# A change to a kernel

A Trainium2 kernel in raw Bass. Each change is traced through the code before it is run; then its result is given, and at the end why.

## The inputs

From the reference program:

~~~python
kernel_name = 'mk_lm_tower_d1_tok_ids768_r4_d7879d'
~~~

The reference program's inputs, by name, type and shape:

~~~text
x: int32 [8, 256]
L0_tok_emb_table: float32 [50257, 64]
L0_tok_spos0: float32 [3, 64]
L0_tok_spos1: float32 [3, 64]
L0_attn_gamma_in: float32 [192]
L0_attn_beta_in: float32 [192]
L0_attn_W_in: float32 [192, 768]
L0_attn_conv_w: float32 [384, 3]
L0_attn_conv_b: float32 [384]
L0_attn_x_proj_w: float32 [2, 384, 44]
L0_attn_dt_w: float32 [2, 12, 384]
L0_attn_dt_b: float32 [2, 384]
L0_attn_A_log: float32 [2, 384, 16]
L0_attn_D_skip: float32 [2, 384]
L0_attn_merge_w: float32 [2]
L0_attn_gamma_out: float32 [384]
L0_attn_beta_out: float32 [384]
L0_attn_W_out: float32 [384, 192]
L0_ffn_router_w: float32 [8, 192]
L0_ffn_probe_w: float32 [24, 192]
L0_ffn_router_emb: float32 [8, 24]
L0_ffn_fatigue: float32 [8]
L0_ffn_energy: float32 [8]
L0_ffn_w_fast1: float32 [8, 192, 768]
L0_ffn_w_slow1: float32 [8, 192, 768]
L0_ffn_h_fast1: float32 [8, 192, 768]
L0_ffn_m_gate1: float32 [8]
L0_ffn_b1: float32 [8, 768]
L0_ffn_w_fast2: float32 [8, 768, 192]
L0_ffn_w_slow2: float32 [8, 768, 192]
L0_ffn_h_fast2: float32 [8, 768, 192]
L0_ffn_m_gate2: float32 [8]
L0_ffn_b2: float32 [8, 192]
~~~

## The kernel

This version passes the check below. Parts that the changes do not touch are left out, as marked.

~~~python
import concourse.bass as bass
from concourse import mybir
from contextlib import ExitStack
FP32 = mybir.dt.float32
BF16 = mybir.dt.bfloat16
I32 = mybir.dt.int32
U32 = mybir.dt.uint32
ALU = mybir.AluOpType
ACT = mybir.ActivationFunctionType
AX = mybir.AxisListType
P = 128
BATCH, SEQ = 8, 256
TOK = BATCH * SEQ
TILES = TOK // P
SUB = 64
NPOS = 3
C = 192
KT, KC = 2, C // 2
DI = 384
DB = DI // P
NS = 16
RANK = 12
GT = 512
NG = TOK // GT
TG = GT // P
SG = GT // SEQ
PAIR = 2
UG = 2 * (NS // PAIR)
NU = NG * UG
# ... lines 30 to 35 stand in the diff
SP = 3
DR = 24
RC = E + DR + 1 + E
EPS = 1e-5
CH_CONV, CH_CB, CH_DTB, CH_ALOG, CH_D = 0, 3, 4, 6, 38
# ... lines 41 to 47 stand in the diff
GATE_W = 2 * TG * DI
SKEW, LINE = 6, 16
DTU_AT = 37856
class Steps:
    def __init__(self, eng, sem, base=0):
        self.eng, self.sem, self.base, self.n = eng, sem, base, 0
    def __call__(self, ins):
# ... lines 55 to 61 left out
def build(nc, tok, emb, spos, pos, chan, w_in, gb_in, xproj, dt_w, gb_out, w_out, merge, w_route, emb_t,
          energy, fatigue, gates12, b1, b2, wf1, ws1, hf1, wf2, ws2, hf2, gates_dram, b_rows, x_rows, y_rows, out):
    ctx = ExitStack()
    with ctx:
        def sb(name, shape, dt=FP32):
            return ctx.enter_context(nc.sbuf_tensor(name, shape, dt))
        def sem(name):
            return ctx.enter_context(nc.semaphore(name))
# ... lines 70 to 75 left out
        gb_in_sb = sb("gb_in_sb", [KC, KT, 2])
        merge_sb = sb("merge_sb", [P, 2])
        row_scale = sb("row_scale", [P, 1])
        w_route_sb = sb("w_route_sb", [KC, KT, RC])
# ... lines 80 to 82 left out
        mg_sb = sb("mg_sb", [P, 2, E])
        b2_sb = sb("b2_sb", [E, C])
# ... lines 85 to 91 left out
        before = sb("before", [P, P])
# ... lines 93 to 99 left out
        ln_in = sb("ln_in", [P, TILES, C])
        ln_flat = ln_in[:].rearrange("p a b -> p (a b)")
        resid = sb("resid", [P, TILES, C])
# ... lines 103 to 105 left out
        mv2 = sb("mv2", [P, TILES, 2])
        rs2 = sb("rs2", [P, TILES])
# ... lines 108 to 118 left out
        ARENA = 44032
        arena = sb("arena", [P, ARENA])
        used = [0]
        def cut(shape, dt=FP32, parts=P):
            n = 1
            for s in shape:
                n *= s
            words = n if dt != BF16 else n // 2
            assert used[0] + words <= ARENA, used[0]
            v = arena[0:parts, used[0]:used[0] + words]
            used[0] += words
            if dt != FP32:
                v = v.bitcast(dt)
            if len(shape) == 2:
                v = v.rearrange("p (a b) -> p a b", b=shape[1])
            if len(shape) == 3:
                v = v.rearrange("p (a b c) -> p a b c", b=shape[1], c=shape[2])
            if len(shape) == 4:
                v = v.rearrange("p (a b c d) -> p a b c d", b=shape[1], c=shape[2], d=shape[3])
            return v
        u_all = [cut([DB, GT]) for _ in range(NG)]
        y_all = [m.rearrange("p a b -> p (a b)").rearrange("p (t d) -> p t d", d=DI) for m in u_all]
        used[0] += SKEW
        temps = used[0]
        dt_all = [[cut([DB, GT]) for _ in range(2)] for _ in range(NG)]
        used[0] += LINE - SKEW
        bt = cut([TILES, 2 * NS])
        fronts = used[0]
        used[0] += SKEW
        c_bc = [None] + [cut([PAIR, GT]) for _ in range(C_BUFS - 1)]
        used[0] += LINE - SKEW
        decay = [[cut([PAIR, GT]) for _ in range(DB)] for _ in range(2)]
        state = [cut([PAIR, GT]) for _ in range(STATES)]
        x_t = [cut([TG, DI]) for _ in range(2)]
        b_diag = [cut([TG, P]) for _ in range(2)]
        dtu_t = [[ln_flat[:, TG * DI * d:TG * DI * (d + 1)].rearrange("p (t c) -> p t c", t=TG) for d in range(2)],
                 [cut([TG, DI]) for _ in range(2)]]
        used[0] = max(used[0], DTU_AT)
# ... lines 157 to 163 stand in the diff
        sz = [cut([TG, DI]) for _ in range(2)]
        gate_in = [cut([2, TG, DI]) for _ in range(2)]
        used[0] = fronts
        w_in_sb = cut([KT, 2 * DI], parts=KC)
        pos_sb = cut([2, C])
        spos_sb = cut([2, NPOS, SUB])
        w_probe = cut([C], parts=DR)
        w_x = cut([DB, P])
        dt_w_sb = cut([DI], parts=64)
        gb_out_sb = cut([2, DI])
        after_params = used[0]
# ... lines 175 to 181 left out
        mix = [cut([HT, SUB]) for _ in range(2)]
        used[0] = after_params
        lb = [cut([GT]) for _ in range(2)]
        sp_pos, sp_e, sp_w = zip(*[[cut([DB, GT]) for _ in range(3)] for _ in range(SP)])
        assert used[0] <= dtu_at, (used[0], dtu_at)
        used[0] -= 3 * DB * GT
        xn = [cut([TG, C]) for _ in range(2)]
        xn_t = [cut([KT, GT], parts=KC) for _ in range(2)]
        used[0] = 0
        slot_rows = cut([SLOTS, C])
        slot_flat = slot_rows.rearrange("p a b -> p (a b)")
        HOT_B, HOT_A = TOP * TILES * P // 2, TOP * TILES * SLOTS
        PART = TOP * TILES // 4
        hot_b = slot_flat[:, 0:HOT_B].bitcast(BF16).rearrange("p (a b) -> p a b", b=P)
        hot_a = slot_flat[:, HOT_B:HOT_B + HOT_A].bitcast(BF16).rearrange("p (a h b) -> p a h b", b=SLOTS, h=2)
        is_slot = slot_flat[:, HOT_B + HOT_A:HOT_B + 2 * HOT_A].rearrange("p (a b) -> p a b", b=SLOTS)
        w1_at = used[0]
# ... lines 199 to 206 stand in the diff
        routed = cut([TILES, RC])
        w_out_sb = cut([DB, C])
        rt = {n: cut([TILES, E]) for n in ("a", "b", "logit", "top", "hot0", "hot1", "gate", "f")}
        rt_i = cut([TILES, E], U32)
        rt_sq = cut([TILES, DR])
        tables = used[0]
        rt_1 = {n: sb("rt1_" + n, [P, TILES]) for n in ("n2", "n", "m", "r", "tp", "d", "e", "s", "g0", "g1")}
        w2_flat = w2.rearrange("p a b c -> p (a b c)")
        w1_all = w1.rearrange("p e a b -> p (e a b)")
        def y_back(g):
# ... lines 217 to 229 stand in the diff
        H_BANKS = (0, 4)
        gate_t = ln_flat[0:E, 0:TOK]
        by_et = [ln_flat[:, TOK + E * TILES * i:TOK + E * TILES * (i + 1)] for i in range(8)]
        tot, run_tot, offs, not_first = (m.rearrange("p (e t) -> p e t", e=E) for m in by_et[0:4])
        full, hots, *picked = (m.rearrange("p (t e) -> p t e", e=E) for m in by_et[4:8])
        used[0] = tables
        B2_BANKS, B2_AT = (3, 4, 5, 6, 7, 0, 1, 2), P
        where_f, slot_f, place_f = (cut([TOP, TILES]) for _ in range(3))
        where_i, slot_i, place_i = (cut([TOP, TILES], I32) for _ in range(3))
        past = cut([SLOTS, E], parts=1)
        past_n = cut([SLOTS], parts=1)
        slot_expert = cut([SLOTS], I32, parts=1)
        cnt_i, cnt_s = (cut([E], I32) for _ in range(2))
        n_slots, end_slot, base_row = (cut([E]) for _ in range(3))
        held = cut([SLOTS])
        empty = cut([SLOTS])
        empty_s = cut([SLOTS])
# ... lines 247 to 252 stand in the diff
        s_tok = sem("tokens_loaded")
        s_front = sem("front_loaded")
        s_par = sem("params_loaded")
        s_rows = [sem("rows_gathered_0"), sem("rows_gathered_1")]
        s_ln_in = sem("layer_norm_variance_ready")
        s_rstd_in = sem("layer_norm_rstd_ready")
# ... lines 259 to 296 left out
        s_gate_ld = [sem(f"gate_terms_loaded_{i}") for i in range(4)]
# ... lines 298 to 315 left out
        s_yn = sem("y_normed")
        s_yt_ps = sem("y_transposed")
        s_yt = sem("y_t_ready")
        s_o_ps = sem("out_product")
        s_xg = sem("x_g_ready")
        s_xg_ps = sem("x_g_transposed")
# ... lines 322 to 324 left out
        s_nrm = sem("norms_summed")
        s_nrm_r = sem("norms_rooted")
        s_gd = sem("gate_difference_ready")
        s_ge = sem("gate_exp_ready")
        s_gate = sem("gates_ready")
        s_gt_ps = sem("gates_transposed")
# ... lines 331 to 345 stand in the diff
        s_held = sem("held_product")
        s_src = sem("source_rows_ready")
        s_dst = sem("slot_tables_ready")
        s_gather = sem("slot_gather_done")
        s_slot_in = sem("slots_gathered")
        s_one = sem("bias_ones_ready")
# ... lines 352 to 371 left out
        def unit_of(u):
            g, r = divmod(u, UG)
            return g, r // 2, r % 2
        def alone(eng):
            eng.sem_inc(s_passed, 1)
        block = ctx.enter_context(nc.Block())
        @block.sync
        def _(sp):
            sp.dma_start(tok_sb[:], tok).then_inc(s_tok, 16)
            sp.dma_start(spos_sb.rearrange("p a b c -> p (a b c)"), spos.to_broadcast([P, 2 * NPOS * SUB])).then_inc(s_front, 16)
            sp.dma_start(pos_sb, pos).then_inc(s_front, 16)
            sp.wait_ge(s_setup_v, 1)
            loads = [(chan_sb[:], chan), (w_in_sb, w_in), (gb_in_sb[:], gb_in),
                     (dt_w_sb[0:RANK, :], dt_w[0]), (dt_w_sb[32:32 + RANK, :], dt_w[1]),
                     (merge_sb[:], merge.to_broadcast([P, 2])),
                     (gb_out_sb.rearrange("p a b -> p (a b)"), gb_out.to_broadcast([P, 2 * DI]))]
            for d in range(2):
                loads.append((row_scale[64 + NS * d:64 + NS * (d + 1), :], merge[:, d:d + 1].to_broadcast([NS, 1])))
                for at, first, n in ((32 * d, 0, RANK), (64 + NS * d, RANK, NS), (96 + NS * d, RANK + NS, NS)):
                    loads.append((w_x[:, :, at:at + n], xproj[:, d, :, first:first + n]))
            loads += [(w_route_sb[:, :, 0:E + DR], w_route), (emb_t_sb[:], emb_t[0:DR, 0:E]), (w_probe, emb_t[0:DR, E:E + C]),
                      (energy_sb[:], energy.to_broadcast([P, E])), (fatigue_sb[:], fatigue.to_broadcast([P, E])),
                      (mg_sb[:].rearrange("p a b -> p (a b)"), gates12.to_broadcast([P, 2 * E])),
                      (b2_sb[:], b2)]
            assert len(loads) == PAR_LOADS, len(loads)
            for dst, src in loads:
                sp.dma_start(dst, src).then_inc(s_par, 16)
            for g in range(NG):
                sp.wait_ge(s_gate_in, g + 1)
                sp.dma_start(gates_dram[g], gate_in[g % 2].rearrange("p a b c -> p (a b c)")).then_inc(s_gate_st[g % 2], 16)
            for g in range(NG):
                sp.wait_ge(s_lb, g + 1)
                for d in range(2):
                    sp.dma_start(c_rows[d, NS * g:NS * (g + 1), :], lb[g % 2][96 + NS * d:96 + NS * (d + 1), :]).then_inc(s_c_st[g % 2], 16)
            def load_c(u):
                g, pair, d = unit_of(u)
                first = NS * g + PAIR * pair
                sp.dma_start(c_bc[u % C_BUFS].rearrange("p n t -> p (n t)"),
                             c_rows[d, first:first + PAIR, :].rearrange("(o n) t -> o (n t)", o=1).to_broadcast([P, PAIR * GT])).then_inc(s_c_ld[u % C_BUFS], 16)
            for i in range(2):
                sp.wait_ge(s_c_st[i], 32 * NG // 2)
# ... lines 413 to 430 stand in the diff
                sp.dma_start(y_back(g), y_rows[TOP * GT * g:TOP * GT * (g + 1), :].rearrange("(t p k) c -> p t (k c)", p=P, k=TOP)).then_inc(s_back[g], 16)
            for g in range(NG):
                sp.wait_ge(s_final, g + 1)
                sp.dma_start(out[GT * g:GT * (g + 1), :].rearrange("(t p) c -> p t c", p=P), resid[:, TG * g:TG * (g + 1), :]).then_inc(s_store, 16)
            sp.wait_ge(s_store, 16 * NG)
        @block.gpsimd
        def _(pool):
            g_ = nc.gpsimd
            st = Steps(pool, p_step)
            pool.wait_ge(s_tok, 16)
            for t in range(TILES):
                g_.indirect_dma_start(out=rows[:, t, :], out_offset=None, in_=emb,
                                      in_offset=bass.IndirectOffsetOnAxis(ap=tok_sb[:, t:t + 1].bitcast(U32), axis=0)).then_inc(s_rows[t // HT], 16)
            st(g_.memset(ident[:], 0.0))
            st.wait()
            g_.affine_select(out=ident[:], in_=ident[:], compare_op=ALU.not_equal, fill=1.0, base=0,
                             pattern=[[-1, P]], channel_multiplier=1).then_inc(s_ident, 1)
            st(g_.memset(before[:], 1.0))
            st(g_.iota(iota_i[:], pattern=[[1, E]], base=0, channel_multiplier=0))
            st(g_.iota(iota_pi[:], pattern=[[1, P]], base=0, channel_multiplier=0))
            st(g_.iota(row_ii[:], pattern=[[1, TOP], [TOP * P, TILES]], base=1, channel_multiplier=TOP))
            st(g_.iota(spare_i[:], pattern=[[P, SLOTS]], base=TOP * TOK + 1, channel_multiplier=1))
            st.wait()
            g_.affine_select(out=before[:], in_=before[:], compare_op=ALU.is_ge, fill=0.0, base=-1,
# ... lines 455 to 459 left out
            for k in range(NPOS):
                o = dst if k == 0 else mix[1]
                st.then(g_.tensor_tensor(o, spos_sb[:, 1:2, k, :].to_broadcast([P, HT, SUB]),
                                         sel_w[:, half, 1, k:k + 1].to_broadcast([P, HT, SUB]), ALU.mult))
                if k:
                    ins = g_.tensor_tensor(dst, dst, mix[1], ALU.add)
# ... lines 466 to 469 left out
            for h in range(2):
                half = slice(HT * h, HT * (h + 1))
                pool.wait_ge(s_lnin, h + 1)
                g_.tensor_tensor(resid[:, half, :], resid[:, half, :], ln_in[:, half, :], ALU.add).then_inc(s_res, 1)
            pool.wait_ge(s_par, 16 * PAR_LOADS)
            for g in range(NG):
# ... lines 476 to 478 left out
                for i in range(2):
                    last = g_.tensor_tensor(gate_in[g % 2][:, i], sz[g % 2], gb_out_sb[:, i:i + 1, :].to_broadcast([P, TG, DI]), ALU.mult)
                last.then_inc(s_gate_in, 1)
            for n in range(2 * NG):
                pool.wait_ge(s_c, n + 1)
                g_.tensor_tensor(sp_pos[n % SP], sp_pos[n % SP], sp_w[n % SP], ALU.subtract).then_inc(s_rc, 1)
# ... lines 485 to 490 stand in the diff
                if blk == 0 and r in (4, 9) and g + 1 < NG:
# ... lines 492 to 545 stand in the diff
                g_.indirect_dma_start(out=y_rows, out_offset=bass.IndirectOffsetOnAxis(ap=dst_row[:, s:s + 1].bitcast(U32), axis=0),
                                      in_=slot_rows[:, s, :], in_offset=None).then_inc(s_scatter, 16)
            pool.wait_ge(s_scatter, 16 * SLOTS)
        @block.vector
        def _(dve):
            v = nc.vector
            st = Steps(dve, v_step)
# ... lines 553 to 571 left out
            def select(h):
# ... lines 573 to 576 left out
                v.tensor_tensor(sel_d[:, half], six, sel_m[:, half].unsqueeze(3).to_broadcast([P, HT, 2, NPOS]), ALU.subtract).then_inc(s_sel_d, 1)
# ... lines 578 to 592 left out
            def embed(h):
                half = slice(HT * h, HT * (h + 1))
                dve.wait_ge(s_cp, h + 1)
                st.then(v.scalar_tensor_tensor(
                    resid[:, half, :].rearrange("p (b t) c -> p b (t c)", t=2), ln_in[:, half, :].rearrange("p (b t) c -> p b (t c)", t=2),
                    float(C) ** 0.5, pos_sb.rearrange("p t c -> p (t c)").unsqueeze(1).to_broadcast([P, BATCH // 2, 2 * C]),
                    ALU.mult, ALU.add))
                moments(lambda t: resid[:, HT * h + t, :], HT * h, HT, mv, s_ln)
            def norm_twice(h):
# ... lines 602 to 605 left out
                v.tensor_tensor(mv2[:, half, 1], mv[:, half, 1], nt1[:, half], ALU.mult).then_inc(s_ln_in, 1)
                for t in range(HT * h, HT * (h + 1)):
                    last = v.tensor_scalar(ln_in[:, t, :], resid[:, t, :], mv[:, t, 0:1], rs[:, t:t + 1], ALU.subtract, ALU.mult)
# ... lines 609 to 611 left out
                newton(HT * h, HT, mv2, rs2)
            def norm_in(g):
                if g >= 2:
                    dve.wait_ge(s_xn_ps, g - 1)
                for t in range(TG):
                    i = g * TG + t
                    last = v.tensor_scalar(xn[g % 2][:, t, :], ln_in[:, i, :], rs2[:, i:i + 1], None, ALU.mult)
                last.then_inc(s_xn, 1)
            def constants():
# ... lines 621 to 632 left out
                st(v.tensor_tensor(row_hi[:], row_id[:], row_lo[:], ALU.subtract))
# ... lines 634 to 670 left out
            def correction(n):
# ... lines 672 to 674 left out
                v.scalar_tensor_tensor(w, w, -1.0, e, ALU.add, ALU.subtract).then_inc(s_c, 1)
# ... lines 676 to 685 left out
            for n in range(2 * NG):
                correction(n)
                if n == 0:
                    dve.wait_ge(s_rset, 1)
                    st.then(v.tensor_copy(gain_1[:], ps[:, 1, 0:E]))
                    v.tensor_copy(w_route_sb[:, :, E + DR + 1:RC], ps[0:KC, 1, E:(1 + KT) * E].rearrange("p (k e) -> p k e", k=KT)).then_inc(s_wr, 1)
# ... lines 692 to 699 left out
            def scan(i):
                u, blk = divmod(i, DB)
# ... lines 702 to 718 left out
            def keep_dtu_t(g, d, t):
                n = 8 * g + TG * d + t
                dve.wait_ge(s_dtu_ps, n + 1)
                v.tensor_copy(dtu_t[g % 2][d][:, t, :], ps[:, T_BANK, 0:DI]).then_inc(s_dtu_t, 1)
            for g in range(NG):
                for r in range(UG):
                    for blk in range(DB):
                        scan(IG * g + DB * r + blk)
                        if blk == 1 and g + 1 < NG and 6 <= r < 6 + 2 * TG:
                            keep_dtu_t(g + 1, *divmod(r - 6, TG))
# ... lines 729 to 733 left out
            def gate_y(g):
                dve.wait_ge(s_gate_ld[g], 16)
                for t in range(TG):
                    i = TG * g + t
                    st(v.scalar_tensor_tensor(y_all[g][:, t, :], y_all[g][:, t, :], mv[:, i, 0:1], gate_back[g][:, 0, t, :],
                                              ALU.subtract, ALU.mult))
                st.wait()
                for t in range(TG):
                    i = TG * g + t
                    last = v.scalar_tensor_tensor(y_all[g][:, t, :], y_all[g][:, t, :], rs[:, i:i + 1], gate_back[g][:, 1, t, :],
                                                  ALU.mult, ALU.add)
                last.then_inc(s_yn, 1)
            def add_layer(g):
                dve.wait_ge(s_o_ps, g + 1)
                part = resid[:, TG * g:TG * (g + 1), :]
                v.tensor_tensor(part.rearrange("p (a b) c -> p a (b c)", b=2), part.rearrange("p (a b) c -> p a (b c)", b=2),
                                ps[:, 3:5, 0:2 * C], ALU.add).then_inc(s_added, 1)
                dve.wait_ge(s_added, g + 1)
                moments(lambda t: resid[:, TG * g + t, :], TG * g, TG, mv2, s_ln2)
# ... lines 753 to 764 stand in the diff
            gate_y(0)
            keep_y(NG - 1)
            moments_y(NG - 1)
            for g in range(NG):
                if g + 1 == NG - 1:
                    dve.wait_ge(s_rstd_y, 2)
                    newton(TG * (NG - 1), TG, mv, rs)
                if g + 1 < NG:
# ... lines 773 to 780 stand in the diff
            st.wait()
            dve.sem_inc(s_nrm_r, 1)
            dve.wait_ge(s_nrm_r, 3)
            st(v.tensor_scalar(rt_1["m"][:], rt_1["n"][:], 1e-12, None, ALU.max))
            st(v.tensor_scalar(gain_r[:], gain[:], 1e-12, None, ALU.max))
            st.wait()
            st(v.reciprocal(rt_1["r"][:], rt_1["m"][:]))
            st(v.reciprocal(gain_1[:], gain_r[:]))
            st(v.tensor_scalar(rt_1["tp"][:], routed[:, :, E + DR], 0.02 / C, None, ALU.mult))
            st(v.tensor_scalar(gain_p[:], gain[:], 1.0, None, ALU.add))
            st(v.tensor_tensor(bias_e[:], energy_sb[:], fatigue_sb[:], ALU.subtract))
# ... lines 792 to 809 left out
            v.tensor_tensor(rt_1["d"][:], rt["top"][:, :, 1], rt["top"][:, :, 0], ALU.subtract).then_inc(s_gd, 1)
# ... lines 811 to 835 left out
            st.then(v.tensor_tensor(base_row, end_slot, n_slots, ALU.subtract))
            st(v.tensor_scalar(base_row, base_row, float(P), None, ALU.mult))
            st.then(v.tensor_tensor(offs, run_tot, tot, ALU.subtract))
# ... lines 839 to 841 left out
            dve.sem_inc(s_counted, 1)
# ... lines 843 to 857 left out
            for h, part in enumerate((row_hi, row_lo)):
                st(v.tensor_tensor(hot_a[:, :, h, :], is_slot, each(part[:], SLOTS), ALU.mult))
            st.wait()
            for part in range(4):
                turn = slice(PART * part, PART * (part + 1))
# ... lines 863 to 872 left out
            for i in range(2):
                last = v.memset(slot_x_t[i][KC:KC + 1, KT - 1, :], 1.0)
            last.then_inc(s_one, 1)
            for first, bank, n in ((5, 0, 3), (0, 3, 5)):
                part = resid[:, 2 * first:2 * (first + n), :].rearrange("p (a b) c -> p a (b c)", b=2)
                last = v.tensor_tensor(part, part, ps[:, bank:bank + n, B2_AT:B2_AT + 2 * C], ALU.add)
# ... lines 879 to 885 left out
            def keep(s):
                dve.wait_ge(s_o2, s + 2)
                row = slot_rows[:, bass.ds(s, 1), :].rearrange("p a c -> p (a c)") if not isinstance(s, int) else slot_rows[:, s, :]
                v.tensor_copy(row, ps[:, 3, 0:C]).then_inc(s_y, 1)
            dve.sem_inc(s_y, 1)
# ... lines 891 to 896 left out
            for g in range(NG):
# ... lines 898 to 900 left out
                if g:
                    tiles = slice(TG * g, TG * (g + 1))
                    for t in range(TG):
                        i = g * TG + t
                        st(v.scalar_tensor_tensor(resid[:, i, :], y_back(g)[:, t, 0:C], rt_1["g0"][:, i:i + 1], resid[:, i, :], ALU.mult, ALU.add))
                    dve.wait_ge(s_scaled, g)
                    st.wait()
                    v.tensor_tensor(resid[:, tiles, :], resid[:, tiles, :], y_back(g)[:, :, C:2 * C], ALU.add).then_inc(s_final, 1)
                    continue
                for k in range(TOP):
                    for t in range(TG):
                        i = g * TG + t
                        last = v.scalar_tensor_tensor(resid[:, i, :], y_back(g)[:, t, C * k:C * k + C], rt_1[f"g{k}"][:, i:i + 1],
                                                      resid[:, i, :], ALU.mult, ALU.add)
# ... lines 915 to 920 left out
        def _(act):
# ... lines 922 to 924 left out
            def rstd(t0, n, m, root, ready, k, done):
                act.wait_ge(ready, k)
                st.then(a.activation(nt2[:, t0:t0 + n], m[:, t0:t0 + n, 1], ACT.Ln, bias=eps_sb[:]))
                a.activation(root[:, t0:t0 + n], nt2[:, t0:t0 + n], ACT.Exp, scale=-0.5).then_inc(done, 1)
            act.wait_ge(s_setup_v, 1)
            def select_exp(h):
# ... lines 931 to 933 left out
                a.activation(ln_in[:, half, 0:SUB], rows[:, half], ACT.Copy).then_inc(s_cp, 1)
            def norm_roots(h):
                rstd(HT * h, HT, mv, rs, s_ln, h + 1, s_rstd)
                rstd(HT * h, HT, mv2, rs2, s_ln_in, h + 1, s_rstd_in)
# ... lines 938 to 941 left out
            def keep_xn_t(g):
# ... lines 943 to 945 left out
                for k in range(KT):
                    a.activation(xn_t[g % 2][:, k, :], ps[0:KC, k, :], ACT.Identity, scale=gb_in_sb[:, k, 0:1],
# ... lines 948 to 952 left out
            for g in range(NG):
# ... lines 954 to 957 left out
                for t in range(TG):
                    n = TG * g + t
                    act.wait_ge(s_z, n + 1)
                    a.activation(sz[g % 2][:, t, :], ps[:, 5 + n % 3, 0:DI], ACT.Silu).then_inc(s_sz, 1)
# ... lines 962 to 964 left out
            def keep_lb(g):
# ... lines 966 to 968 left out
                a.activation(lb[g % 2], ps[:, 0, :], ACT.Copy, scale=row_scale[:]).then_inc(s_lb, 1)
            def keep_bt(g):
                act.wait_ge(s_bt_ps, g + 1)
                a.activation(bt[:, TG * g:TG * (g + 1), :], ps[:, 1, 0:TG * 2 * NS].rearrange("p (t n) -> p t n", t=TG), ACT.Copy).then_inc(s_bt, 1)
            a.preload_act_table_set("natural_log_exp_and_others")
            keep_lb(0)
            for g in range(NG):
                for d in range(2):
# ... lines 977 to 994 left out
                    a.activation(sp_e[n % SP], dt, ACT.Exp, scale=-1.0).then_inc(s_e, 1)
# ... lines 996 to 1001 left out
            def keep_first_dtu_t(d):
                act.wait_ge(s_dtu_ps, TG * (d + 1))
                for t in range(TG):
                    at = DT_BANK * GT + DB * GT * d + DI * t
                    a.activation(dtu_t[0][d][:, t, :], ps[:].rearrange("p a b -> p (a b)")[:, at:at + DI], ACT.Copy).then_inc(s_dtu_t, 1)
            def scale_x(u):
# ... lines 1008 to 1011 left out
                for t in range(TG):
                    col = NS * d + PAIR * pair
                    a.activation(x_t[u % 2][:, t, :], dtu_t[g % 2][d][:, t, :], ACT.Copy, scale=bt[:, TG * g + t, col:col + 1])
                for t in range(TG):
                    col = NS * d + PAIR * pair + 1
                    last = a.activation(b_diag[u % 2][:, t, :], ident[:], ACT.Copy, scale=bt[:, TG * g + t, col:col + 1])
                last.then_inc(s_x_t, 1)
            def exps(u):
                g, pair, d = unit_of(u)
                lo, hi = (1, SEQ) if d == 0 else (0, SEQ - 1)
                for blk in range(DB):
                    if u >= 2:
                        act.wait_ge(s_scan, DB * (u - 2) + blk + 1)
                    out_a = decay[d][blk].rearrange("p n (s t) -> p n s t", t=SEQ)
                    src = dt_all[g][d][:, blk, :].rearrange("p (s t) -> p s t", t=SEQ)
                    for n in range(PAIR):
# ... lines 1028 to 1033 stand in the diff
            keep_first_dtu_t(0)
            act.wait_ge(s_dt, 2 * NG)
            for i in range(2):
                act.wait_ge(s_c_st[i], 32 * NG // 2)
            for d in range(2):
                for blk in range(DB):
                    edge = decay[d][blk].rearrange("p n (s t) -> p n s t", t=SEQ)[:, :, :, 0 if d == 0 else SEQ - 1]
                    last = a.activation(edge, zeros[:], ACT.Copy)
            last.then_inc(s_edge, 1)
            act.wait_ge(s_bt, NG)
            scale_x(0)
            keep_first_dtu_t(1)
            act.wait_ge(s_edge, 1)
            for u in range(NU):
                g, r = divmod(u, UG)
# ... lines 1049 to 1074 stand in the diff
                a.activation(x_g_t[g % 2], ps[0:KC, 5:5 + KT, :], ACT.Copy).then_inc(s_xg_t, 1)
            def keep_routed(g):
# ... lines 1077 to 1092 stand in the diff
                if g == NG - 1:
                    act.wait_ge(s_wr, 1)
                    a.activation(gain[:], gain_1[:], ACT.Sqrt).then_inc(s_nrm_r, 1)
                elif g:
                    route(g - 1)
                if g:
                    keep_routed(g - 1)
            route(NG - 1)
            keep_routed(NG - 1)
# ... lines 1102 to 1122 stand in the diff
                    act.wait_ge(s_xt_ps, s - 1)
                a.activation(x_cur[half], slot_rows[:, bass.ds(s, 1), :].rearrange("p a c -> p (a c)"), ACT.Copy).then_inc(s_xc, 1)
            def keep_x_t(s, half):
                act.wait_ge(s_xt_ps, s + 1)
                if not isinstance(s, int) or s >= 2:
                    act.wait_ge(s_h_ps, s - 1)
                a.activation(slot_x_t[half][0:KC], ps[0:KC, 2, 0:KT * P].rearrange("p (k t) -> p k t", t=P), ACT.Copy).then_inc(s_xt, 1)
            def copy_w(s, half):
                e = a.value_load(slot_expert[0:1, bass.ds(s, 1)], min_val=0, max_val=E - 1)
                act.wait_ge(s_w1, e + 1)
                if not isinstance(s, int) or s >= 2:
                    act.wait_ge(s_h_ps, s - 1)
                a.activation(w1_cur[half].rearrange("p a b -> p (a b)"), w1_all[:, bass.ds(e * (KT * H), KT * H)], ACT.Copy).then_inc(s_wc, 1)
# ... lines 1136 to 1159 left out
            for g in range(1, NG):
                act.wait_ge(s_back[g], 16)
                for t in range(TG):
                    y = y_back(g)[:, t, C:2 * C]
                    last = a.activation(y, y, ACT.Copy, scale=rt_1["g1"][:, TG * g + t:TG * g + t + 1])
                last.then_inc(s_scaled, 1)
        @block.tensor
        def _(pe):
            t_ = nc.tensor
            mm = t_.matmul
            def transpose(o, src, parts, start=True, at=0):
                return mm(o, src, ident[at:at + parts, at:at + parts], start=start, stop=True, is_transpose=True, skip_group_check=True)
            pe.wait_ge(s_ident, 1)
            pe.wait_ge(s_par, 16 * (PAR_LOADS))
            def norm_transposes(g):
                pe.wait_ge(s_xn, g + 1)
                for t in range(TG):
                    for k in range(KT):
                        last = transpose(ps[0:KC, k, P * t:P * t + P], xn[g % 2][:, t, KC * k:KC * k + KC], P)
                last.then_inc(s_xn_ps, 1)
            norm_transposes(0)
            for g in range(NG):
                x = xn_t[g % 2]
                pe.wait_ge(s_xn_t, KT * (g + 1))
                for blk in range(DB):
                    if g:
                        pe.wait_ge(s_conv, DB * (g - 1) + blk + 1)
                    for k in range(KT):
                        last = mm(ps[:, 2 + blk, :], w_in_sb[:, k, P * blk:P * blk + P], x[:, k, :], start=k == 0, stop=k == KT - 1)
# ... lines 1189 to 1191 left out
                for t in range(TG):
# ... lines 1193 to 1195 left out
                    for k in range(KT):
                        last = mm(ps[:, 5 + n % 3, 0:DI], x[:, k, P * t:P * t + P], w_in_sb[:, k, DI:2 * DI], start=k == 0, stop=k == KT - 1)
# ... lines 1198 to 1210 left out
            for k in range(KT):
                last = mm(ps[0:KC, 1, (1 + k) * E:(2 + k) * E], w_probe[:, KC * k:KC * k + KC], emb_t_sb[:], start=True, stop=True)
# ... lines 1213 to 1230 left out
            def dtu_transposes(g, d, t, at):
                for blk in range(DB):
                    c = at + P * blk
                    last = transpose(ps[:, c // GT, c % GT:c % GT + P], dtu[:, blk, P * t:P * t + P], P)
                last.then_inc(s_dtu_ps, 1)
            for d in range(2):
                pe.wait_ge(s_dtu, d + 1)
                pe.wait_ge(s_pos, DB * (2 * NG - 1 + d))
                for t in range(TG):
                    dtu_transposes(0, d, t, DT_BANK * GT + DB * GT * d + DI * t)
            def x_blocks_of(i):
                u, blk = divmod(i, DB)
                g, _, d = unit_of(u)
# ... lines 1244 to 1255 left out
            def add(i):
                g, k = divmod(i, IG)
# ... lines 1258 to 1261 left out
                for n in range(PAIR):
                    for t in range(TG):
                        c = t * DB + blk
                        first = k == 0 and n == 0 and (t == 0 or c // 4 != (c - DB) // 4)
                        last = transpose(y_ps[:, P * c:P * c + P], state[i % STATES][:, n, P * t:P * t + P], P, start=first)
# ... lines 1267 to 1278 left out
            for i in range(ITEMS + LAG):
# ... lines 1280 to 1283 left out
                if i < ITEMS and i % DB == DB - 1:
                    g, r = divmod(i // DB, UG)
                    if 2 <= r < 2 + TG:
                        skip_term(g, r - 2)
                    if g + 1 < NG and 5 <= r < 5 + 2 * TG:
                        d, t = divmod(r - 5, TG)
                        pe.wait_ge(s_dtu, 2 * (g + 1) + d + 1)
                        pe.wait_ge(s_dtu_t, 8 * (g + 1) + r - 5)
                        dtu_transposes(g + 1, d, t, T_BANK * GT)
# ... lines 1293 to 1295 left out
            def y_transposes(g):
                pe.wait_ge(s_yn, g + 1)
# ... lines 1298 to 1303 left out
            def out_product(g):
# ... lines 1305 to 1307 left out
                for t in range(TG):
                    for blk in range(DB):
                        last = mm(ps[:, 3 + t // 2, C * (t % 2):C * (t % 2) + C], y_t[g % 2][:, blk, P * t:P * t + P], w_out_sb[:, blk, :],
                                  start=blk == 0, stop=blk == DB - 1)
                last.then_inc(s_o_ps, 1)
            def route(g):
                pe.wait_ge(s_xg, g + 1)
                if g:
# ... lines 1316 to 1322 stand in the diff
                    pe.wait_ge(s_r, g)
                for t in range(TG):
                    for k in range(KT):
                        last = mm(ps[:, 7, P * t:P * t + RC], x_g_t[g % 2][:, k, P * t:P * t + P], w_route_sb[:, k, :],
                                  start=k == 0, stop=k == KT - 1)
                last.then_inc(s_r_ps, 1)
# ... lines 1329 to 1341 left out
            for part in range(4):
                for t in range(TG):
                    last = transpose(ps[0:E, 3 + part, P * t:P * t + P], rt["gate"][:, TG * part + t, :], P)
# ... lines 1345 to 1347 left out
            for i in range(TILES):
                bank = B2_BANKS[i // 2]
                mm(ps[:, bank, B2_AT + C * (i % 2):B2_AT + C * (i % 2 + 1)], gate_t[:, P * i:P * i + P], b2_sb[:], start=True, stop=True,
# ... lines 1351 to 1357 left out
            w2_all = w2.rearrange("p e a b -> p (e a b)")
            def expert_of(s):
                return t_.value_load(slot_expert[0:1, bass.ds(s, 1)], min_val=0, max_val=E - 1)
            def x_transposes(s, half):
                pe.wait_ge(s_xc, s + 1)
                for k in range(KT):
                    last = transpose(ps[0:KC, 2, P * k:P * k + P], x_cur[half][:, KC * k:KC * k + KC], P)
                last.then_inc(s_xt_ps, 1)
            def first_product(s, half):
# ... lines 1367 to 1370 left out
                for j in range(HB):
                    for k in range(KT):
                        last = mm(ps[:, H_BANKS[half] + j // 3, P * (j % 3):P * (j % 3) + P], w1_cur[half][0:KC + k, k, P * j:P * j + P],
                                  slot_x_t[half][0:KC + k, k, :], start=k == 0, stop=k == KT - 1)
                last.then_inc(s_h_ps, 1)
            def second_product(s, half, e):
                pe.wait_ge(s_w2, e + 1)
                pe.wait_ge(s_h, s + 1)
                pe.wait_ge(s_y, s + 1)
                for j in range(HB):
                    last = mm(ps[:, 3, 0:C], h_t[half][:, j, :], w2_all[:, bass.ds(e * (HB * C) + j * C, C)], start=j == 0, stop=j == HB - 1)
# ... lines 1382 to 1385 left out
            pe.sem_inc(s_o2, 1)
# ... lines 1387 to 1400 left out
def _positions():
    import numpy as np
    depth = C // 2
# ... lines 1404 to 1407 left out
    return np.ascontiguousarray(table.reshape(SEQ // P, P, C).transpose(1, 0, 2))
def kernel(**inputs):
# ... lines 1410 to 1417 left out
    chan = np.concatenate([a["attn_conv_w"], a["attn_conv_b"][:, None], a["attn_dt_b"].T,
                           a["attn_A_log"].transpose(1, 0, 2).reshape(DI, 2 * NS), a["attn_D_skip"].T], axis=1)
    arrays = {
# ... lines 1421 to 1425 left out
        "w_in": per_channel(a["attn_W_in"], KT),
        "gb_in": per_channel(np.stack([a["attn_gamma_in"], a["attn_beta_in"]], axis=1), KT),
# ... lines 1428 to 1432 left out
        "w_route": per_channel(np.concatenate([a["ffn_router_w"].T, a["ffn_probe_w"].T], axis=1), KT),
# ... lines 1434 to 1437 left out
        "b1": a["ffn_b1"].reshape(1, E, H),
        "b2": a["ffn_b2"],
        "wf1": per_expert(a["ffn_w_fast1"], KT),
        "ws1": per_expert(a["ffn_w_slow1"], KT),
        "hf1": per_expert(a["ffn_h_fast1"], KT),
        "wf2": per_expert(a["ffn_w_fast2"], HB),
        "ws2": per_expert(a["ffn_w_slow2"], HB),
        "hf2": per_expert(a["ffn_h_fast2"], HB),
# ... lines 1446 to 1448 left out
    aps = {k: nc.dram_tensor(k, m.shape, mybir.dt.from_np(m.dtype), kind="ExternalInput").ap() for k, m in arrays.items()}
    out = nc.dram_tensor("out", (TOK, C), FP32, kind="ExternalOutput").ap()
    gates_dram = nc.dram_tensor("gates_dram", (NG, P, GATE_W), FP32, kind="Internal").ap()
    b_rows = nc.dram_tensor("b_rows", (2, NG * NS, GT), FP32, kind="Internal").ap()
    x_rows = nc.dram_tensor("x_rows", (TOK, C), FP32, kind="Internal").ap()
    y_rows = nc.dram_tensor("y_rows", (TOP * TOK + SLOTS * P, C), FP32, kind="Internal").ap()
    build(nc, gates_dram=gates_dram, b_rows=b_rows, x_rows=x_rows, y_rows=y_rows, out=out, **aps)
    r = run_bass_kernel_spmd(nc, [arrays], core_ids=[0])
    return r.results[0]["out"].reshape(BATCH, SEQ, C)
~~~

## The check

Each version is built for the chip and then run in the instruction-level simulator with its race detector on. The run must end, and the outputs must be finite and agree with the reference within bounds. A version can fail by a data race, a semaphore race, a deadlock, NaN or inf, wrong values, a read of memory that it has not written, or a refusal by the build. The simulator fills memory that was never written with NaN and refuses most reads of bytes that still belong to an earlier tile.

## Change 1, to the kernel above

~~~diff
--- before.py
+++ after.py
@@ -30,6 +30,7 @@
 IG = UG * DB
 ITEMS = NG * IG
 E, H = 8, 768
+EACH = NU // E
 HB = H // P
 HT = TILES // 2
 STATES, C_BUFS = 4, 3
@@ -41,7 +42,6 @@
 CH = 40
 SHIFT = P.bit_length() - 1
 TOP = 2
-RAWS = 3
 SLOTS = (TOP * TOK - E) // P + E
 BATCHES = (0, 2, 8, 16, 24, 32, SLOTS)
 HH = H // 2
@@ -157,7 +157,8 @@
         dtu = cut([DB, GT])
         used[0] += SKEW
         c_bc[0] = cut([PAIR, GT])
-        scan_end = used[0]
+        used[0] = ARENA - KT * H - HB * C
+        stage1, stage2 = cut([KT, H], parts=KC), cut([HB, C])
         dtu_at = DTU_AT
         used[0] = temps
         conv = [cut([DB, GT]) for _ in range(2)]
@@ -199,8 +200,6 @@
         w1 = cut([E, KT, H], parts=KC + 1)
         w2_at = used[0]
         w2 = cut([E, HB, C])
-        raw1 = [cut([KT, H], parts=KC) for _ in range(RAWS)]
-        raw2 = [cut([HB, C]) for _ in range(RAWS)]
         slot_x_t = [cut([KT, P], parts=KC + 1) for _ in range(2)]
         x_cur = [cut([C]) for _ in range(2)]
         w1_cur = [cut([KT, H], parts=KC + 1), ln_flat[0:KC + 1, KT * H:2 * KT * H].rearrange("p (a b) -> p a b", b=H)]
@@ -217,13 +216,12 @@
             return w2_flat[:, TG * TOP * C * g:TG * TOP * C * (g + 1)].rearrange("p (t c) -> p t c", t=TG)
         LATE = E // 2
         used[0] = w1_at + LATE * KT * H
-        gate_even, gate_odd = (cut([2, TG, DI]) for _ in range(2))
+        gate_back = [None] + [cut([2, TG, DI]) for _ in range(2)]
         assert used[0] <= w2_at
         used[0] = temps
-        gate_back = [cut([2, TG, DI]), gate_odd, gate_even, gate_odd]
+        gate_back[0] = cut([2, TG, DI])
         used[0] = w2_at + LATE * HB * C
         y_t = [cut([DB, GT]) for _ in range(2)]
-        x_g = [cut([TG, C]) for _ in range(2)]
         assert used[0] <= w2_at + E * HB * C
         x_g_t = [ln_flat[0:KC, KT * GT * i:KT * GT * (i + 1)].rearrange("p (k t) -> p k t", k=KT) for i in range(2)]
         h_t = [ln_flat[:, H * i:H * (i + 1)].rearrange("p (a b) -> p a b", b=P) for i in range(2)]
@@ -247,6 +245,10 @@
         src_2 = cut([SLOTS], I32)
         src_row = cut([SLOTS], I32)
         dst_row = cut([SLOTS], I32)
+        gate_back.append(cut([2, TG, DI]))
+        x_g = [cut([TG, C]) for _ in range(NG)]
+        sum1 = nc.dram_tensor("summed_first", (E, KC, KT, H), FP32, kind="Internal").ap()
+        sum2 = nc.dram_tensor("summed_second", (E, P, HB, C), FP32, kind="Internal").ap()
         ps = ctx.enter_context(nc.psum_tensor("ps", [P, 8, 512], FP32))
         Y, X_BANK, T_BANK = 0, 3, 7
         y_ps = ps[:, Y:Y + DB, :].rearrange("p a b -> p (a b)")
@@ -331,15 +333,17 @@
         s_gt = sem("gates_t_ready")
         s_counted = sem("counts_read")
         s_acc = sem("accumulator_started")
-        s_slow = [sem(f"slow_weights_loaded_{i}") for i in range(RAWS)]
+        s_slow = sem("slow_weights_staged")
         s_slow_w = sem("slow_weights_scaled")
-        s_fast = [sem("fast_weights_added_0"), sem("fast_weights_added_1")]
-        s_hebb = [sem("hebbian_weights_added_0"), sem("hebbian_weights_added_1")]
+        s_fast = sem("fast_weights_added")
+        s_hebb = sem("hebbian_weights_added")
+        s_summed = sem("summed_weights_stored")
+        s_w_ld = [sem(f"summed_weights_loaded_{e}") for e in range(E)]
         s_w1 = sem("first_weights_ready")
         s_w2 = sem("second_weights_ready")
         s_scaled = sem("second_outputs_scaled")
         s_bias = sem("bias_row_loaded")
-        s_xs = [sem("expert_inputs_stored_0"), sem("expert_inputs_stored_1")]
+        s_xs = sem("expert_inputs_stored")
         s_hots = sem("hots_ready")
         s_cnt = sem("counts_product")
         s_place = sem("places_ready")
@@ -413,18 +417,48 @@
             load_c(0)
             sp.wait_ge(s_dt, 2 * NG)
             sp.wait_ge(s_rset, 1)
+            def stage_slow(e):
+                if e:
+                    sp.wait_ge(s_summed, 32 * e)
+                sp.dma_start(stage1, ws1[e]).then_inc(s_slow, 16)
+                sp.dma_start(stage2, ws2[e]).then_inc(s_slow, 16)
+            def store_sum(e):
+                sp.wait_ge(s_hebb, 32 * (e + 1))
+                sp.dma_start(sum1[e], stage1).then_inc(s_summed, 16)
+                sp.dma_start(sum2[e], stage2).then_inc(s_summed, 16)
             for u in range(1, NU):
                 if u >= C_BUFS:
                     sp.wait_ge(s_mul, DB * (u - C_BUFS + 1))
                 load_c(u)
+                e, r = divmod(u - 2, EACH)
+                if r == EACH - 1 and e >= 0:
+                    store_sum(e)
+                if r == 0 and e < E:
+                    stage_slow(e)
                 if u == UG + C_BUFS + 1:
                     sp.dma_start(gate_back[0].rearrange("p a b c -> p (a b c)"), gates_dram[0]).then_inc(s_gate_ld[0], 16)
+            store_sum(E - 1)
             sp.wait_ge(s_sum, ITEMS)
+            sp.wait_ge(s_summed, 32 * E)
+            def load_weights(e):
+                sp.dma_start(w1[0:KC, e], sum1[e]).then_inc(s_w_ld[e], 16)
+                sp.dma_start(w2[:, e], sum2[e]).then_inc(s_w_ld[e], 16)
+            for g in (1, 2):
+                sp.wait_ge(s_gate_ld[g], 16)
+            for e in (2, 3):
+                load_weights(e)
+            sp.wait_ge(s_yn, 1)
+            for e in (0, 1):
+                load_weights(e)
+            sp.wait_ge(s_yn, NG)
+            sp.wait_ge(s_o_ps, NG)
+            sp.wait_ge(s_xs, 16 * NG)
+            for e in range(LATE, E):
+                load_weights(e)
             for e in range(E):
-                if e >= RAWS:
-                    sp.wait_ge(s_slow_w, e - RAWS + 1)
-                sp.dma_start(raw1[e % RAWS], ws1[e]).then_inc(s_slow[e % RAWS], 16)
-                sp.dma_start(raw2[e % RAWS], ws2[e]).then_inc(s_slow[e % RAWS], 16)
+                sp.wait_ge(s_w_ld[e], 32)
+                sp.sem_inc(s_w1, 1)
+                sp.sem_inc(s_w2, 1)
             sp.wait_ge(s_o2, SLOTS + 1)
             sp.wait_ge(s_scatter, 16 * SLOTS)
             for g in range(NG):
@@ -485,6 +519,9 @@
             def times_u(g, d):
                 pool.wait_ge(s_dtu_ps, TG * (2 * g + d))
                 g_.tensor_tensor(dtu, dt_all[g][d], u_all[g], ALU.mult).then_inc(s_dtu, 1)
+            def add_weights(e, first, second, added):
+                g_.dma_start(stage1, first[e], accum_op=ALU.add).then_inc(added, 16)
+                g_.dma_start(stage2, second[e], accum_op=ALU.add).then_inc(added, 16)
             for i in range(ITEMS):
                 u, blk = divmod(i, DB)
                 g, r = divmod(u, UG)
@@ -492,54 +529,25 @@
                     times_u(g + 1, r // 9)
                 if blk == 0:
                     pool.wait_ge(s_c_ld[u % C_BUFS], 16 * (u // C_BUFS + 1))
+                e, part = divmod(i - 3 * DB, EACH * DB)
+                if part == 1 and 0 <= e < E:
+                    pool.wait_ge(s_slow_w, e + 1)
+                    add_weights(e, wf1, wf2, s_fast)
+                if part == 2 * DB + 1 and 0 <= e < E:
+                    pool.wait_ge(s_fast, 32 * (e + 1))
+                    add_weights(e, hf1, hf2, s_hebb)
                 pool.wait_ge(s_scan, i + 1)
                 g_.tensor_tensor(state[i % STATES], state[i % STATES], c_bc[u % C_BUFS], ALU.mult).then_inc(s_mul, 1)
-            def add_weights(e, first, second, added):
-                g_.dma_start(w1[0:KC, e], first[e], accum_op=ALU.add).then_inc(added[e % 2], 16)
-                g_.dma_start(w2[:, e], second[e], accum_op=ALU.add).then_inc(added[e % 2], 16)
-            def add_fast(e):
-                pool.wait_ge(s_slow_w, e + 1)
-                add_weights(e, wf1, wf2, s_fast)
-            def add_hebbian(e):
-                pool.wait_ge(s_fast[e % 2], 32 * (e // 2 + 1))
-                add_weights(e, hf1, hf2, s_hebb)
-            def weights_done(e):
-                pool.wait_ge(s_hebb[e % 2], 32 * (e // 2 + 1))
-                pool.sem_inc(s_w1, 1)
-                pool.sem_inc(s_w2, 1)
             def gather(first, end):
                 for s in range(first, end):
                     g_.indirect_dma_start(out=slot_rows[:, s, :], out_offset=None, in_=x_rows,
                                           in_offset=bass.IndirectOffsetOnAxis(ap=src_row[:, s:s + 1].bitcast(U32), axis=0)).then_inc(s_gather, 16)
-            for e in range(LATE):
-                add_fast(e)
-                if e:
-                    add_hebbian(e - 1)
-            add_hebbian(LATE - 1)
-            for e in (LATE, LATE + 1):
-                add_fast(e)
-            for e in (LATE, LATE + 1):
-                add_hebbian(e)
-            for e in range(LATE):
-                weights_done(e)
             pool.wait_ge(s_src, 1)
-            for i in range(2):
-                pool.wait_ge(s_xs[i], 16 * NG // 2)
+            pool.wait_ge(s_xs, 16 * NG)
             for b, (first, end) in enumerate(zip(BATCHES, BATCHES[1:])):
                 gather(first, end)
                 pool.wait_ge(s_gather, 16 * end)
                 pool.sem_inc(s_slot_in, end - first)
-                if b == 1:
-                    for e in (LATE + 2, LATE + 3):
-                        add_fast(e)
-                    weights_done(LATE)
-                    weights_done(LATE + 1)
-                if b == 2:
-                    for e in (LATE + 2, LATE + 3):
-                        add_hebbian(e)
-                if b == 3:
-                    for e in (LATE + 2, LATE + 3):
-                        weights_done(e)
             pool.wait_ge(s_dst, 1)
             for s in range(SLOTS):
                 pool.wait_ge(s_y, s + 2)
@@ -753,12 +761,9 @@
             def norm_x(g):
                 dve.wait_ge(s_rstd2, g + 1)
                 newton(TG * g, TG, mv2, rs2)
-                if g >= 2:
-                    dve.wait_ge(s_xg_ps, g - 1)
-                    dve.wait_ge(s_xs[g % 2], 16)
                 for t in range(TG):
                     i = TG * g + t
-                    last = v.tensor_scalar(x_g[g % 2][:, t, :], resid[:, i, :], mv2[:, i, 0:1], rs2[:, i:i + 1], ALU.subtract, ALU.mult)
+                    last = v.tensor_scalar(x_g[g][:, t, :], resid[:, i, :], mv2[:, i, 0:1], rs2[:, i:i + 1], ALU.subtract, ALU.mult)
                 last.then_inc(s_xg, 1)
             dve.wait_ge(s_rstd_y, 1)
             newton(0, TG * (NG - 1), mv, rs)
@@ -773,8 +778,7 @@
                     gate_y(g + 1)
                 add_layer(g)
                 norm_x(g)
-            for i in range(2):
-                dve.wait_ge(s_xs[i], 16 * NG // 2)
+            dve.wait_ge(s_xs, 16 * NG)
             dve.wait_ge(s_r, NG)
             dve.wait_ge(s_nrm, 1)
             st(v.tensor_reduce(rt_1["n2"][:], rt_sq, AX.X, ALU.add))
@@ -1028,6 +1032,11 @@
                         last = a.activation(out_a[:, n, :, lo:hi], src[:, :, lo:hi], ACT.Exp,
                                             scale=neg_a[:, blk, d, PAIR * pair + n:PAIR * pair + n + 1])
                     last.then_inc(s_decay, 1)
+            def scale_slow(e):
+                act.wait_ge(s_slow, 32 * (e + 1))
+                for staged, parts, row in ((stage1, KC, 0), (stage2, P, 1)):
+                    last = a.activation(staged, staged, ACT.Copy, scale=mg_sb[0:parts, row, e:e + 1])
+                last.then_inc(s_slow_w, 1)
             act.wait_ge(s_res, 2)
             act.wait_ge(s_xn, NG)
             act.wait_ge(s_xn_ps, NG)
@@ -1049,26 +1058,25 @@
                 exps(u)
                 if u + 1 < NU:
                     scale_x(u + 1)
+                if u % EACH == 3:
+                    scale_slow(u // EACH)
                 if u == UG * (NG - 1) + 4:
                     rstd(0, TG * (NG - 1), mv, rs, s_ln_y, NG - 1, s_rstd_y)
             def load_gate(g):
                 act.dma_start(gate_back[g].rearrange("p a b c -> p (a b c)"), gates_dram[g]).then_inc(s_gate_ld[g], 16)
             act.wait_ge(s_sum, ITEMS)
             act.dma_start(w_out_sb, w_out).then_inc(s_w_out, 16)
-            load_gate(1)
-            load_gate(2)
+            for g in range(1, NG):
+                load_gate(g)
             rstd(TG * (NG - 1), TG, mv, rs, s_ln_y, NG, s_rstd_y)
             def keep_y_t(g):
                 act.wait_ge(s_yt_ps, g + 1)
                 if g >= 2:
                     act.wait_ge(s_o_ps, g - 1)
                 a.activation(y_t[g % 2], ps[:, 0:DB, :], ACT.Copy).then_inc(s_yt, 1)
-                if g == 1:
-                    act.wait_ge(s_yn, g + 1)
-                    load_gate(g + 2)
             def route(g):
                 act.wait_ge(s_xg, g + 1)
-                act.dma_start(x_rows[GT * g:GT * (g + 1), :].rearrange("(t p) c -> p t c", p=P), x_g[g % 2]).then_inc(s_xs[g % 2], 16)
+                act.dma_start(x_rows[GT * g:GT * (g + 1), :].rearrange("(t p) c -> p t c", p=P), x_g[g]).then_inc(s_xs, 16)
                 act.wait_ge(s_xg_ps, g + 1)
                 if g >= 2:
                     act.wait_ge(s_r_ps, g - 1)
@@ -1077,16 +1085,10 @@
                 act.wait_ge(s_r_ps, g + 1)
                 a.activation(routed[:, TG * g:TG * (g + 1), :],
                              ps[:, 7, :].rearrange("p (t c) -> p t c", t=TG)[:, :, 0:RC], ACT.Copy).then_inc(s_r, 1)
-            def scale_slow(e):
-                act.wait_ge(s_slow[e % RAWS], 32 * (e // RAWS + 1))
-                for raw, w, parts, row in ((raw1, w1, KC, 0), (raw2, w2, P, 1)):
-                    last = a.activation(w[0:parts, e], raw[e % RAWS], ACT.Copy, scale=mg_sb[0:parts, row, e:e + 1])
-                last.then_inc(s_slow_w, 1)
             keep_y_t(0)
             for g in range(NG):
                 if g + 1 < NG:
                     keep_y_t(g + 1)
-                scale_slow(g)
                 if g == NG - 1:
                     route(g - 1)
                 rstd(TG * g, TG, mv2, rs2, s_ln2, g + 1, s_rstd2)
@@ -1102,21 +1104,16 @@
             act.dma_start(w1[KC:KC + 1, :, 1, :], b1).then_inc(s_bias, 16)
             act.wait_ge(s_yn, NG)
             act.wait_ge(s_o_ps, NG)
-            for i in range(2):
-                act.wait_ge(s_xs[i], 16 * NG // 2)
+            act.wait_ge(s_xs, 16 * NG)
             act.wait_ge(s_r, NG)
             a.activation(rt_sq, routed[:, :, E:E + DR], ACT.Square).then_inc(s_nrm, 1)
             act.wait_ge(s_nrm_r, 2)
             a.activation(rt_1["n"][:], rt_1["n2"][:], ACT.Sqrt).then_inc(s_nrm_r, 1)
-            for e in range(LATE, E - 2):
-                scale_slow(e)
             act.wait_ge(s_gd, 1)
             a.activation(rt_1["e"][:], rt_1["d"][:], ACT.Exp).then_inc(s_ge, 1)
             for part in range(4):
                 act.wait_ge(s_gt_ps, part + 1)
                 a.activation(gate_t[:, GT * part:GT * (part + 1)], ps[0:E, 3 + part, :], ACT.Copy).then_inc(s_gt, 1)
-            for e in range(E - 2, E):
-                scale_slow(e)
             def copy_x(s, half):
                 act.wait_ge(s_slot_in, s + 1)
                 if not isinstance(s, int) or s >= 2:
@@ -1316,7 +1313,7 @@
                     pe.wait_ge(s_xg_t, g)
                 for t in range(TG):
                     for k in range(KT):
-                        last = transpose(ps[0:KC, 5 + k, P * t:P * t + P], x_g[g % 2][:, t, KC * k:KC * k + KC], P)
+                        last = transpose(ps[0:KC, 5 + k, P * t:P * t + P], x_g[g][:, t, KC * k:KC * k + KC], P)
                 last.then_inc(s_xg_ps, 1)
                 pe.wait_ge(s_xg_t, g + 1)
                 if g:
~~~

### Trace

1. Hunks in order.
- `EACH = NU // E` = 64 // 8 = 8. `RAWS` goes.
- `stage1`/`stage2` are cut at the arena's end. `scan_end` goes.
- `raw1`/`raw2` go, so every later cut moves down.
- `gate_back` gets four buffers, `x_g` gets four, and DRAM `sum1`/`sum2` appear.
- `s_slow`, `s_fast`, `s_hebb` and `s_xs` become single semaphores. `s_summed` and `s_w_ld[8]` are new.
- SP stages the slow weights, stores the sums, later loads `w1`/`w2`, and increments `s_w1`/`s_w2`.
- Pool's accumulating DMAs move into the scan loop. The old add/done helpers go.
- DVE `norm_x` loses its reuse waits.
- ACT `scale_slow` moves into the unit loop, `load_gate(3)` moves earlier, and the `s_yn` wait in `keep_y_t` goes.
- PE reads `x_g[g]`.

2. Scan layout, in words. `u_all` ends at 6144; `temps` = 6150; `dt_all` ends at 18438; `bt` spans 18448–18960. `c_bc[1..2]` end at 21014; `decay` spans 21024–27168; `state` ends at 31264; `x_t` at 34336; `b_diag` at 35360; `dtu_t[1]` at 38432. That exceeds `DTU_AT`, so `dtu` is 38432–39968 and `c_bc[0]` is 39974–40998. The stages take 1536 + 1152 = 2688, so 41344–44032. They fit exactly under `ARENA` and miss the scan buffers. The softplus temporaries end at 37840, under the 37856 assert.

3. Late layout. `SLOTS` = 39. `slot_rows` 0–7488, `w1` 7488–19776, `w2` to 28992, `slot_x_t` to 29504, `x_cur` to 29888, `w1_cur[0]` to 31424. Then `routed` to 32080, `w_out_sb` to 32656, the `rt` tables to 33808, `rt_sq` to 34192 = `tables`. Slot tables through `dst_row` end at 35048. `gate_back[3]` 35048–38120, `x_g` 38120–41192. That is 152 words below the stage. The space holds, and the assert in `cut` passes.

4. Does the staging schedule pair up? SP: u=1 gives (-1,7), which `e >= 0` rejects. u=2 stages 0, u=9 stores 0, u=10 stages 1, u=34 stages 4, u=57 stores 6, u=58 stages 7. `store_sum(E - 1)` follows the loop. ACT scales e at u=8e+3, last at 59. Pool adds fast at i=10+24e and hebbian at i=16+24e, last at 178 and 184, below 192. All eight experts occur on each engine.

5. Is each stage handoff ordered? `s_slow` 32(e+1) → ACT in place → `s_slow_w` → Pool fast → `s_fast` 32(e+1) → hebbian → `s_hebb` 32(e+1) → SP store → `s_summed` 32e before the next load. Every wait asks for the full total of all issued DMAs, so out-of-order completion cannot satisfy it early. The Trainium skill (DMA: Bandwidth & Descriptors) demands such a wait between accumulating DMAs on the same bytes; `pool.wait_ge(s_fast, 32 * (e + 1))` supplies it.

6. Can the new waits form a cycle? Take e=1. ACT, after `exps(11)` and `scale_x(12)`, waits for stage 1. SP issues it at u=10, needing `s_mul` ≥ 24 and hebbian 0, which Pool issues at i=16. Those items are in units up to 7, whose decays and x tiles ACT has already produced, and SP loaded c through unit 9 first. Pool stops at i=34 for `s_slow_w`. ACT's `exps(11)` needs scans to 30, which Pool's earlier multiplies permit. `scale_x(12)` needs unit 10's x blocks, consumed before scan 33, which Pool has seen. For e=7, ACT u=59 needs SP u=58 (`s_mul` 168) and hebbian 6 at i=160: the same slack. PE's transposes at r=5 wait on `times_u` at r=4 (blk 0), behind Pool's stop at r=3, but releasing that stop needs nothing from them. No cycle.

7. Early loads. After `s_sum` ≥ ITEMS every Pool multiply and PE read of scan data is finished. Experts 2,3 land on 10560–13632 and 22080–24384: old `dt_all` and `decay`. They meet neither `gate_back[1..2]` (13632–19776) nor `y_t` (24384–27456). Experts 0,1 overlap `gate_back[0]` (6150–9222); `sp.wait_ge(s_yn, 1)` covers it. Experts 4–7 overlap `gate_back[1..2]` and `y_t`; `s_yn` ≥ 4 and `s_o_ps` ≥ 4 cover those. DRAM sums are complete after `s_summed` ≥ 256.

8. `gate_back[3]` covers the tail of `b_diag` and part of `dtu_t[1]`. ACT loads it after `s_sum` ≥ ITEMS, and those readers precede the last sums. `w_out_sb` now sits on `x_t`, under the same wait. `x_g` covers `dtu`, `c_bc[0]` and 312 words of `dtu_t[1]`. Its DVE write follows `s_o_ps`, raised by PE after all adds, hence after Pool's `s_mul`. Closed transitively.

9. Removed `norm_x` waits protected a two-buffer ring; four separate `x_g` replace it. The four stores share `s_xs`, but every reader waits for 64. Removing `s_yn` ≥ 2 from `keep_y_t` leaves PE's `pe.wait_ge(s_yn, g + 1)` before `s_yt_ps`.

10. `copy_w` waits `s_w1` ≥ e+1. SP increments in order after `s_w_ld[e]` ≥ 32. The bias goes to partition 96, the loads to 0–95: disjoint. Partition 96 with k=0 is copied too, so is it written? `dt_all` covers 7488–18438, and `gate_back[2]` writes 16704–19776 in full, including the scan's gaps. No NaN there.

11. Operand rules. The accumulating DMAs stay on GpSimd, and plain loads and stores on SP. ACT in place on SBUF with a `[P,1]` scale from `mg_sb`: its load is ordered through PE's `s_par` wait and `s_xn_ps`. Whether `mg_sb` is processed further on chip lies in left-out lines. The same holds for `scan_end` uses and any early writes to the moved tables. Semaphores grow by four; the total is not printed.

12. Weighing: no printed line fails. The riskiest new access is the reuse of `stage1`/`stage2`, closed by `sp.wait_ge(s_summed, 32 * e)` and `sp.wait_ge(s_hebb, 32 * (e + 1))`; the next is experts 0,1 over `gate_back[0]`, closed by `s_yn`. The forecast is that it passes, the residual doubt resting on unseen lines.

Verdict before the run: it passes the check (chance of passing: 80 in 100).

### Result

The version passed the check. It also gave the right result on a Trainium2 chip.

## Why change 1 passed

A near version failed with a data race:

~~~text
RaceCondition: Single-core race (core 0)
WRITE(arena) without proper synchronization with prior op READ(arena) that updates summed_weights_stored to 240, but this WRITE only waited on summed_weights_stored >= 224. The prior op is SDMA packets on HWDGE queue of SP (qSPDynamicHW) engines 0,1,2,3,4,5,6,7,8,9,10,11,12,13,14,15 (#132 on engine 0).
Prior Instruction I-273 :  SP DMACopy wait:S[hebbian_weights_added]>=256 out=[dt.float32@summed_first_set+1032192:[[1536, 96], [1, 1536]]] in=[dt.float32@arena_set+40998:[[44032, 96], [1, 1536]]] queue=qSPDynamicHW mode=Copy oob_is_err=True cce_op=AluOpType.bypass single_packet=False ant_dge_precooked=True  update:S[summed_weights_stored]+=16
[cut]
~~~

From that version to this one:

~~~diff
--- before.py
+++ after.py
@@ -158,4 +158,5 @@
         used[0] += SKEW
         c_bc[0] = cut([PAIR, GT])
+        used[0] = ARENA - KT * H - HB * C
         stage1, stage2 = cut([KT, H], parts=KC), cut([HB, C])
         dtu_at = DTU_AT
~~~

The easiest place to break is the upper end of the late layout. `x_g` is cut after `gate_back[3]` and occupies words 38120–41192; `x_g[3]` is 40424–41192. The only wait for the last stores is SP's `sp.wait_ge(s_summed, 32 * E)`. No printed DVE wait on `norm_x`'s path needs 256. Address separation therefore protects the stage: `used[0] = ARENA - KT * H - HB * C` puts `stage1` at 41344, 152 words above the end of `x_g`.

The near version lacks that line. Its `stage1` starts at the end of `c_bc[0]`, 40998, the offset in the message. The named read has output offset 1032192 = 7 × 96 × 1536, so it is `store_sum(7)` sending `stage1` to `sum1`, raising `summed_weights_stored` from 224 to 240. The message does not name the write. Likely it is `norm_x(3)` writing `x_g[3]`, the printed late buffer that reaches past 40998, over 194 words. The 224 it had inherited is the wait in `stage_slow(7)`, which predates that store.

The deciding rule comes from the message: a write over bytes that a DMA reads needs proper synchronization with that DMA, for which a wait on its increment serves. With disjoint addresses no wait is needed.

The trace in hindsight. The forecast was right. Step 3 decided it: `x_g` at 38120–41192, "152 words below the stage", recounts exactly. It did not say that this gap replaces a wait, and step 12 named the `stage1`/`stage2` reuse and the `gate_back[0]` overlap as riskiest instead; the near version's race was, by the layout, most likely against the upper end of `x_g`. By the printed code step 1's "every later cut moves down" is too wide: `gate_back[0..2]` and `y_t` are cut from reset cursors; `gate_back[0]` and `y_t` stay where they were, and `gate_back[1]` and `gate_back[2]` change places. Step 6's claim about `scale_x(12)` rested on left-out lines, as did step 11 on `mg_sb`. The check's pass settles, for the simulator, step 11's doubts over `mg_sb`, `scan_end`, early writes to moved tables and the semaphore total; the separate correct chip run is its own evidence.

To carry over. When staging buffers stay in use by DMA past a phase and later buffers are cut from the same arena, add up both address ranges; where they meet, the later writer needs to be ordered after the last DMA, for which an ordered path from its full increment serves.
